# RWKV attention plus sorted mixture-of-experts kernel: reordered prologue around routing, DRAM scratch declared as plain internal tensors, and zero-filling of the dispatch buffer

A Trainium2 kernel in Tile, reviewed for correctness before it was run.

## The reference

~~~python
import numpy as np
import jax
import jax.numpy as jnp
def _softmax(x, axis=-1):
    return jax.nn.softmax(x, axis=axis)
def _gelu(x):
    return jax.nn.gelu(x, approximate=True)
def _silu(x):
    return jax.nn.silu(x)
def _sigmoid(x):
    return jax.nn.sigmoid(x)
def _layernorm(x, axis=-1, eps=1e-05):
    m = jnp.mean(x, axis=axis, keepdims=True)
    v = jnp.var(x, axis=axis, keepdims=True)
    return (x - m) / jnp.sqrt(v + eps)
def _scatter_add(tgt, idx, src, axis=0):
    return tgt.at[idx].add(src)
def _segment_sum(src, seg, n):
    return jax.ops.segment_sum(src, seg, n)
kernel_name = 'mk_prb_d1_jaxref_r4_38b7f1'
def setup_inputs(seed: int=0):
    np.random.seed(seed)
    _w = jnp.asarray
    def _L0_attn_setup():
        import jax, jax.numpy as jnp
        import numpy as np
        N_EMBD = 256
        B, T = (8, 512)
        def _wkv_scan(time_decay, time_first, k, v):
            Bn, Tn, Cn = k.shape
            kT = jnp.swapaxes(k, 0, 1)
            vT = jnp.swapaxes(v, 0, 1)
            aa0 = jnp.zeros((Bn, Cn), k.dtype)
            bb0 = jnp.zeros((Bn, Cn), k.dtype)
            pp0 = jnp.full((Bn, Cn), -10000.0, k.dtype)
            def step(carry, kv):
                aa, bb, pp = carry
                kt, vt = kv
                ww = time_first + pp
                p = jnp.maximum(pp, ww)
                e1 = jnp.exp(pp - p)
                e2 = jnp.exp(ww - p)
                wkv_t = (e1 * aa + e2 * vt) / (e1 * bb + e2 + 1e-06)
                ww2 = time_decay + pp
                p2 = jnp.maximum(pp, ww2)
                e1b = jnp.exp(pp - p2)
                e2b = jnp.exp(ww2 - p2)
                aa = e1b * aa + e2b * vt
                bb = e1b * bb + e2b
                return ((aa, bb, p2), wkv_t)
            _, wkvT = jax.lax.scan(step, (aa0, bb0, pp0), (kT, vT))
            return jnp.swapaxes(wkvT, 0, 1)
        key = jax.random.key(seed)
        ks = jax.random.split(key, 7)
        C = N_EMBD
        x = jax.random.normal(ks[0], (B, T, C), dtype=jnp.float32)
        time_decay = jnp.full((C,), -1.0, dtype=jnp.float32)
        time_first = jnp.full((C,), 0.5, dtype=jnp.float32)
        s = 1.0 / np.sqrt(C)
        key_w = jax.random.uniform(ks[1], (C, C), jnp.float32, -s, s)
        value_w = jax.random.uniform(ks[2], (C, C), jnp.float32, -s, s)
        recep_w = jax.random.uniform(ks[3], (C, C), jnp.float32, -s, s)
        out_w = jax.random.uniform(ks[4], (C, C), jnp.float32, -s, s)
        return {'x': x, 'time_decay': time_decay, 'time_first': time_first, 'key_w': key_w, 'value_w': value_w, 'recep_w': recep_w, 'out_w': out_w}
    _L0_attn_in = _L0_attn_setup()
    def _L0_ffn_setup():
        import jax, jax.numpy as jnp
        import numpy as np
        DIM = 256
        INTER = 256
        E = 8
        TOPK = 2
        ROUTE_SCALE = 1.0
        SHARED_INTER = 512
        B, S = (4, 512)
        def _moe_forward(x, gate_w, gate_b, w1, b1, w3, b3, w2, b2, ws1, bs1, ws3, bs3, ws2, bs2):
            Bq, Sq, D = x.shape
            xt = x.reshape(-1, D)
            logits = (xt @ gate_w.T + gate_b).astype(jnp.float32)
            scores = jax.nn.softmax(logits, axis=-1)
            top_w, top_i = jax.lax.top_k(scores, TOPK)
            weights = (top_w * ROUTE_SCALE).astype(x.dtype)
            gate_dense = jnp.sum(jax.nn.one_hot(top_i, E, dtype=x.dtype) * weights[..., None], axis=1)
            def expert(w1e, b1e, w3e, b3e, w2e, b2e):
                h = jax.nn.silu(xt @ w1e.T + b1e) * (xt @ w3e.T + b3e)
                return h @ w2e.T + b2e
            outs = jax.vmap(expert)(w1, b1, w3, b3, w2, b2)
            y = jnp.einsum('etd,te->td', outs, gate_dense)
            z = jax.nn.silu(xt @ ws1.T + bs1) * (xt @ ws3.T + bs3) @ ws2.T + bs2
            return (y + z).reshape(Bq, Sq, D)
        key = jax.random.key(seed)
        ks = jax.random.split(key, 10)
        def w(k, shape, scale=0.02):
            return jax.random.normal(k, shape, jnp.float32) * scale
        return {'x': jax.random.normal(ks[0], (B, S, DIM), jnp.float32), 'gate_w': w(ks[1], (E, DIM)), 'gate_b': jnp.zeros((E,), jnp.float32), 'w1': w(ks[2], (E, INTER, DIM)), 'b1': jnp.zeros((E, INTER), jnp.float32), 'w3': w(ks[3], (E, INTER, DIM)), 'b3': jnp.zeros((E, INTER), jnp.float32), 'w2': w(ks[4], (E, DIM, INTER)), 'b2': jnp.zeros((E, DIM), jnp.float32), 'ws1': w(ks[5], (SHARED_INTER, DIM)), 'bs1': jnp.zeros((SHARED_INTER,), jnp.float32), 'ws3': w(ks[6], (SHARED_INTER, DIM)), 'bs3': jnp.zeros((SHARED_INTER,), jnp.float32), 'ws2': w(ks[7], (DIM, SHARED_INTER)), 'bs2': jnp.zeros((DIM,), jnp.float32)}
    _L0_ffn_in = _L0_ffn_setup()
    _d = {'L0_attn_x': _L0_attn_in['x'], 'L0_attn_time_decay': _L0_attn_in['time_decay'], 'L0_attn_time_first': _L0_attn_in['time_first'], 'L0_attn_key_w': _L0_attn_in['key_w'], 'L0_attn_value_w': _L0_attn_in['value_w'], 'L0_attn_recep_w': _L0_attn_in['recep_w'], 'L0_attn_out_w': _L0_attn_in['out_w'], 'L0_ffn_gate_w': _L0_ffn_in['gate_w'], 'L0_ffn_gate_b': _L0_ffn_in['gate_b'], 'L0_ffn_w1': _L0_ffn_in['w1'], 'L0_ffn_b1': _L0_ffn_in['b1'], 'L0_ffn_w3': _L0_ffn_in['w3'], 'L0_ffn_b3': _L0_ffn_in['b3'], 'L0_ffn_w2': _L0_ffn_in['w2'], 'L0_ffn_b2': _L0_ffn_in['b2'], 'L0_ffn_ws1': _L0_ffn_in['ws1'], 'L0_ffn_bs1': _L0_ffn_in['bs1'], 'L0_ffn_ws3': _L0_ffn_in['ws3'], 'L0_ffn_bs3': _L0_ffn_in['bs3'], 'L0_ffn_ws2': _L0_ffn_in['ws2'], 'L0_ffn_bs2': _L0_ffn_in['bs2']}
    _x0 = _d['L0_attn_x']
    _d['L0_attn_x'] = jax.random.normal(jax.random.fold_in(jax.random.key(seed), 1), (2, 2048, 256), dtype=_x0.dtype)
    del _x0
    return _d
def reference(L0_attn_x, L0_attn_time_decay, L0_attn_time_first, L0_attn_key_w, L0_attn_value_w, L0_attn_recep_w, L0_attn_out_w, L0_ffn_gate_w, L0_ffn_gate_b, L0_ffn_w1, L0_ffn_b1, L0_ffn_w3, L0_ffn_b3, L0_ffn_w2, L0_ffn_b2, L0_ffn_ws1, L0_ffn_bs1, L0_ffn_ws3, L0_ffn_bs3, L0_ffn_ws2, L0_ffn_bs2):
    def _L0_attn_ref(x, time_decay, time_first, key_w, value_w, recep_w, out_w):
        import jax, jax.numpy as jnp
        import numpy as np
        N_EMBD = 256
        B, T = (8, 512)
        def _wkv_scan(time_decay, time_first, k, v):
            Bn, Tn, Cn = k.shape
            kT = jnp.swapaxes(k, 0, 1)
            vT = jnp.swapaxes(v, 0, 1)
            aa0 = jnp.zeros((Bn, Cn), k.dtype)
            bb0 = jnp.zeros((Bn, Cn), k.dtype)
            pp0 = jnp.full((Bn, Cn), -10000.0, k.dtype)
            def step(carry, kv):
                aa, bb, pp = carry
                kt, vt = kv
                ww = time_first + pp
                p = jnp.maximum(pp, ww)
                e1 = jnp.exp(pp - p)
                e2 = jnp.exp(ww - p)
                wkv_t = (e1 * aa + e2 * vt) / (e1 * bb + e2 + 1e-06)
                ww2 = time_decay + pp
                p2 = jnp.maximum(pp, ww2)
                e1b = jnp.exp(pp - p2)
                e2b = jnp.exp(ww2 - p2)
                aa = e1b * aa + e2b * vt
                bb = e1b * bb + e2b
                return ((aa, bb, p2), wkv_t)
            _, wkvT = jax.lax.scan(step, (aa0, bb0, pp0), (kT, vT))
            return jnp.swapaxes(wkvT, 0, 1)
        k = jnp.einsum('btc,dc->btd', x, key_w)
        v = jnp.einsum('btc,dc->btd', x, value_w)
        r = jax.nn.sigmoid(jnp.einsum('btc,dc->btd', x, recep_w))
        wkv = _wkv_scan(time_decay, time_first, k, v)
        return jnp.einsum('btc,dc->btd', r * wkv, out_w)
    def _L0_ffn_ref(x, gate_w, gate_b, w1, b1, w3, b3, w2, b2, ws1, bs1, ws3, bs3, ws2, bs2):
        import jax, jax.numpy as jnp
        import numpy as np
        DIM = 256
        INTER = 256
        E = 8
        TOPK = 2
        ROUTE_SCALE = 1.0
        SHARED_INTER = 512
        B, S = (4, 512)
        def _moe_forward(x, gate_w, gate_b, w1, b1, w3, b3, w2, b2, ws1, bs1, ws3, bs3, ws2, bs2):
            Bq, Sq, D = x.shape
            xt = x.reshape(-1, D)
            logits = (xt @ gate_w.T + gate_b).astype(jnp.float32)
            scores = jax.nn.softmax(logits, axis=-1)
            top_w, top_i = jax.lax.top_k(scores, TOPK)
            weights = (top_w * ROUTE_SCALE).astype(x.dtype)
            gate_dense = jnp.sum(jax.nn.one_hot(top_i, E, dtype=x.dtype) * weights[..., None], axis=1)
            def expert(w1e, b1e, w3e, b3e, w2e, b2e):
                h = jax.nn.silu(xt @ w1e.T + b1e) * (xt @ w3e.T + b3e)
                return h @ w2e.T + b2e
            outs = jax.vmap(expert)(w1, b1, w3, b3, w2, b2)
            y = jnp.einsum('etd,te->td', outs, gate_dense)
            z = jax.nn.silu(xt @ ws1.T + bs1) * (xt @ ws3.T + bs3) @ ws2.T + bs2
            return (y + z).reshape(Bq, Sq, D)
        return _moe_forward(x, gate_w, gate_b, w1, b1, w3, b3, w2, b2, ws1, bs1, ws3, bs3, ws2, bs2)
    x = L0_attn_x
    xn = _layernorm(x, axis=-1)
    x = x + _L0_attn_ref(xn, L0_attn_time_decay, L0_attn_time_first, L0_attn_key_w, L0_attn_value_w, L0_attn_recep_w, L0_attn_out_w) + _L0_ffn_ref(xn, L0_ffn_gate_w, L0_ffn_gate_b, L0_ffn_w1, L0_ffn_b1, L0_ffn_w3, L0_ffn_b3, L0_ffn_w2, L0_ffn_b2, L0_ffn_ws1, L0_ffn_bs1, L0_ffn_ws3, L0_ffn_bs3, L0_ffn_ws2, L0_ffn_bs2)
    return x
_drawn_inputs = setup_inputs
def setup_inputs(seed=0):
    import zlib
    import numpy as np
    out = dict(_drawn_inputs(seed))
    spreads = {'L0_attn_time_decay': (-1.0, 0.6),
     'L0_attn_time_first': (0.5, 0.6),
     'L0_ffn_gate_b': (0.0, 0.549),
     'L0_ffn_b1': (0.0, 0.8),
     'L0_ffn_b3': (0.0, 0.8),
     'L0_ffn_b2': (0.0, 1.03),
     'L0_ffn_bs1': (0.0, 0.8),
     'L0_ffn_bs3': (0.0, 0.8),
     'L0_ffn_bs2': (0.0, 0.372)}
    factors = {'L0_attn_value_w': 4.632,
     'L0_attn_recep_w': 8.0,
     'L0_attn_out_w': 4.587,
     'L0_ffn_w1': 8.0,
     'L0_ffn_w3': 8.0,
     'L0_ffn_w2': 8.0,
     'L0_ffn_ws1': 3.721,
     'L0_ffn_ws3': 4.098}
    for name, (base, spread) in spreads.items():
        noise = np.random.default_rng([zlib.crc32(name.encode()), seed]).standard_normal(out[name].shape)
        drawn = base * np.exp(spread * noise) if base else spread * noise
        out[name] = jnp.asarray(drawn.astype(out[name].dtype))
    for name, factor in factors.items():
        out[name] = (out[name] * factor).astype(out[name].dtype)
    return out
~~~

## The kernel before

This version deadlocked:

~~~text
DeadlockException: Deadlock detected!
Tile aa_1_0_705 (needed by I-706, InstTensorCopy from kernel.py::325) is waiting for a slot of tag 'aa' of pool 'one' (bufs=1); all of that tag's slots are held by aa_0_0_685.
Tile pp_1_0_809 (needed by I-810, InstTensorCopy from kernel.py::268) is waiting for a slot of tag 'pp' of pool 'one' (bufs=1); all of that tag's slots are held by pp_0_1_713.
Tile bb_1_0_826 (needed by I-827, InstTensorCopy from kernel.py::286) is waiting for a slot of tag 'bb' of pool 'one' (bufs=1); all of that tag's slots are held by bb_0_1_730.
Tile e1b_0_1_719 (needed by I-721, InstTensorTensor from kernel.py::276) is waiting for a slot of tag 'e1b' of pool 'one' (bufs=1); all of that tag's slots are held by e1b_0_0_157.
Tile e2b_0_1_720 (needed by I-723, InstTensorScalarPtr from kernel.py::278) is waiting for a slot of tag 'e2b' of pool 'one' (bufs=1); all of that tag's slots are held by e2b_0_0_158.
Tile e2_0_1_718 (needed by I-725, InstTensorScalarPtr from kernel.py::280) is waiting for a slot of tag 'e2' of pool 'one' (bufs=1); all of that tag's slots are held by e2_0_0_156.
Tile po_1_0_887 (needed by I-888, InstMatmult from kernel.py::357) is waiting for a slot of tag 'o' of pool 'ps_o' (bufs=2); all of that tag's slots are held by po_0_0_781, po_0_1_837.
[cut]
~~~

~~~python
from contextlib import ExitStack
import concourse.bass as bass
import concourse.tile as tile
from concourse import mybir
from concourse.ap import dram_disjoint_views
from concourse.bass import ts
from concourse.masks import make_identity
from concourse._compat import with_exitstack
F32 = mybir.dt.float32
I32 = mybir.dt.int32
U32 = mybir.dt.uint32
AF = mybir.ActivationFunctionType
ALU = mybir.AluOpType
AX = mybir.AxisListType
PSUM = bass.MemoryType.PSUM
DRAM = bass.MemoryType.DRAM
ENG = mybir.EngineType
P = 128
B, T, C = 2, 2048, 256
E = 8
I = 256
SI = 512
W = 512
NSTEP = T // W
NC = C // P
NT = W // P
NI = I // P
NSI = SI // P
EPS = 1e-5
NCH = B * NSTEP
G = NCH * NT
TILES = 2 * B * T // P + E - 1
V_B1, V_B3, V_BS1, V_BS3, V_TD, V_TF = 0, E * NI, 2 * E * NI, 2 * E * NI + NSI, 2 * E * NI + 2 * NSI, 2 * E * NI + 2 * NSI + NC
NV = V_TF + NC
@with_exitstack
def rwkv_moe_kernel(
    ctx: ExitStack,
    tc: tile.TileContext,
    x: bass.AP,
    vecs: bass.AP,
    w_gate: bass.AP,
    b_gate: bass.AP,
    w_attn: bass.AP,
    w_exp: bass.AP,
    b_out: bass.AP,
    w_sh13: bass.AP,
    w_sh2: bass.AP,
    out: bass.AP,
):
    nc = tc.nc
    const = ctx.enter_context(tc.tile_pool(name="const", bufs=1))
    one = ctx.enter_context(tc.tile_pool(name="one", bufs=1))
    two = ctx.enter_context(tc.tile_pool(name="two", bufs=2))
    four = ctx.enter_context(tc.tile_pool(name="four", bufs=4))
    p_x = ctx.enter_context(tc.tile_pool(name="p_x", bufs=3))
    p_rw = ctx.enter_context(tc.tile_pool(name="p_rw", bufs=6))
    p_xT = ctx.enter_context(tc.tile_pool(name="p_xT", bufs=NCH))
    p_u = ctx.enter_context(tc.tile_pool(name="p_u", bufs=12))
    dram = ctx.enter_context(tc.tile_pool(name="dram", bufs=1, space=DRAM))
    ps_h = ctx.enter_context(tc.tile_pool(name="ps_h", bufs=4, space=PSUM))
    ps_o = ctx.enter_context(tc.tile_pool(name="ps_o", bufs=2, space=PSUM))
    ps_p = ctx.enter_context(tc.tile_pool(name="ps_p", bufs=2, space=PSUM))
    def fixed(shape, name, dtype=F32):
        return const.tile(shape, dtype, tag=name, name=name)
    def u(shape, name, dtype=F32):
        return p_u.tile(shape, dtype, tag="u", name=name)
    def rows(t, c):
        return t[c % B, ts(c // B, W), :].rearrange("(n p) c -> p n c", p=P)
    def flat(t, c):
        return t[ts(c, W), :].rearrange("(n p) c -> p n c", p=P)
    def chunk(src, name):
        t = p_x.tile([P, NT, C], F32, tag="x", name=name)
        nc.sync.dma_start(t, src)
        return t
    xn_d = dram.tile([B * T, C], F32, tag="xn_d", name="xn_d")
    part_d = dram.tile([B * T, C], F32, tag="part_d", name="part_d")
    bias_d = dram.tile([2 * E * NI, P], F32, tag="bias_d", name="bias_d")
    xs_d = dram.tile([TILES * P, C], F32, tag="xs_d", name="xs_d")
    ys_d = dram.tile([TILES * P, C], F32, tag="ys_d", name="ys_d")
    xs_views = dram_disjoint_views(xs_d, 2 * G)
    vec = fixed([P, NV], "vec")
    nc.sync.dma_start(vec, vecs)
    first = {c: chunk(rows(x, c), f"x_{c}") for c in range(2)}
    wg = fixed([P, NC, E], "wg")
    nc.sync.dma_start(wg, w_gate.rearrange("p (k e) -> p k e", k=NC))
    bg = fixed([P, E], "bg")
    nc.sync.dma_start(bg, b_gate.partition_broadcast(P))
    ws13 = fixed([P, 2, NC, SI], "ws13")
    nc.sync.dma_start(ws13, w_sh13.rearrange("p (m k i) -> p m k i", m=2, k=NC))
    wa = {}
    def load_attn():
        for n, name in enumerate(("wv", "wr", "wo")):
            wa[name] = fixed([P, NC, C], name)
            nc.sync.dma_start(wa[name], w_attn[n].rearrange("p (k d) -> p k d", k=NC))
    ws2 = fixed([P, NSI, C], "ws2")
    we = fixed([P, E, 3, NC, C], "we")
    b2 = fixed([P, E, C], "b2")
    bs2 = fixed([P, C], "bs2")
    b13 = fixed([P, E, 2, I], "b13")
    def load_late():
        nc.sync.dma_start(ws2, w_sh2.rearrange("p (k d) -> p k d", k=NSI))
        nc.sync.dma_start(bs2, b_out[E, :].partition_broadcast(P))
        for e in range(E):
            nc.sync.dma_start(we[:, e], w_exp[e].rearrange("p (m k d) -> p m k d", m=3, k=NC))
            nc.sync.dma_start(b2[:, e, :], b_out[e, :].partition_broadcast(P))
    ident = fixed([P, P], "ident")
    make_identity(nc, ident)
    ones = fixed([P, P], "ones")
    nc.gpsimd.memset(ones, 1.0)
    before = fixed([P, P], "before")
    nc.gpsimd.memset(before, 1.0)
    nc.gpsimd.affine_select(
        out=before, in_=before, pattern=[[1, P]], compare_op=ALU.is_gt, fill=0.0, base=0, channel_multiplier=-1
    )
    zero = fixed([P, 1], "zero")
    nc.gpsimd.memset(zero, 0.0)
    eps = fixed([P, 1], "eps")
    nc.gpsimd.memset(eps, EPS)
    rev = fixed([P, E], "rev")
    for e in range(E):
        nc.gpsimd.memset(rev[:, e : e + 1], float(E - e))
    starts = fixed([P, TILES], "starts")
    nc.gpsimd.iota(starts, pattern=[[P, TILES]], base=0, channel_multiplier=0, allow_small_or_imprecise_dtypes=True)
    tdp = fixed([P, NC], "tdp")
    nc.vector.tensor_scalar(tdp, vec[:, V_TD : V_TD + NC], 0.0, None, ALU.max)
    st_pp = fixed([P, NC], "st_pp")
    nc.gpsimd.memset(st_pp, -10000.0)
    st_bb = fixed([P, NC], "st_bb")
    nc.gpsimd.memset(st_bb, 0.0)
    st_aa = fixed([P, B, NC], "st_aa")
    nc.gpsimd.memset(st_aa, 0.0)
    score = [fixed([P, G], f"score{w}") for w in range(2)]
    slot = [fixed([P, G], f"slot{w}", I32) for w in range(2)]
    owner = fixed([P, TILES], "owner", I32)
    xnT, rw, hid, sums = {}, {}, {}, {}
    lp = ps_o.tile([P, G, E], F32, tag="o", name="lp")
    def norm(c):
        xt = first.pop(c) if c in first else chunk(rows(x, c), f"x_{c}")
        stats = two.tile([P, NT, 6], F32, tag="stats", name=f"stats_{c}")
        mv = two.tile([P, NT, 2], F32, tag="mv", name=f"mv_{c}")
        for n in range(NT):
            nc.vector.bn_stats(stats[:, n, :], xt[:, n, :])
            nc.vector.bn_aggr(mv[:, n, :], stats[:, n, :])
        rstd = two.tile([P, NT], F32, tag="rstd", name=f"rstd_{c}")
        nc.scalar.activation(rstd, mv[:, :, 1], AF.Sqrt, bias=eps)
        nc.vector.reciprocal(rstd, rstd)
        xT = p_xT.tile([P, NC, W], F32, tag="xnT", name=f"xnT_{c}")
        xnT[c] = xT
        tp = [ps_p.tile([P, W], F32, tag="p", name=f"tp_{c}_{k}") for k in range(NC)]
        for n in range(NT):
            nc.vector.tensor_scalar(
                xt[:, n, :], xt[:, n, :], mv[:, n, 0:1], rstd[:, n : n + 1], ALU.subtract, ALU.mult
            )
            for k in range(NC):
                nc.tensor.transpose(tp[k][:, ts(n, P)], xt[:, n, ts(k, P)], ident)
        nc.sync.dma_start(flat(xn_d, c), xt)
        for k in range(NC):
            nc.scalar.copy(xT[:, k, :], tp[k])
        yield
        for n in range(NT):
            for k in range(NC):
                nc.tensor.matmul(
                    lp[:, c * NT + n, :], xT[:, k, ts(n, P)], wg[:, k, :], start=(k == 0), stop=(k == NC - 1)
                )
    def biases():
        bp = ps_p.tile([2 * E * NI, P], F32, tag="p", name="bp")
        nc.tensor.transpose(bp, vec[:, : 2 * E * NI], ident)
        bt = one.tile([2 * E * NI, P], F32, tag="bt", name="bt")
        nc.scalar.copy(bt, bp)
        nc.sync.dma_start(bias_d, bt)
        for m in range(2):
            part = bias_d[ts(m, E * NI), :].rearrange("(e i) p -> e (i p)", e=E)
            nc.sync.dma_start(b13[:, :, m, :], part.partition_broadcast(P))
    def route():
        def ge(name):
            return u([P, G, E], name)
        def over_e(a):
            return a.unsqueeze(2).to_broadcast([P, G, E])
        def small(name, shape=(P, E)):
            return one.tile(list(shape), F32, tag=name, name=name)
        revb = rev.unsqueeze(1).to_broadcast([P, G, E])
        sc, eq, one1, one2 = (ge(n) for n in ("sc", "eq", "one1", "one2"))
        both = u([P, E, G], "both")
        rest = both.rearrange("p e g -> p (e g)").rearrange("p (g e) -> p g e", e=E)
        m, q = small("m", (P, G)), small("q", (P, G))
        nc.vector.tensor_tensor(sc, lp, bg.unsqueeze(1).to_broadcast([P, G, E]), ALU.add)
        nc.vector.tensor_reduce(m, sc, AX.X, ALU.max)
        nc.vector.tensor_tensor(sc, sc, over_e(m), ALU.subtract)
        nc.scalar.activation(sc, sc, AF.Exp)
        nc.vector.tensor_reduce(q, sc, AX.X, ALU.add)
        nc.vector.reciprocal(q, q)
        nc.vector.tensor_tensor(sc, sc, over_e(q), ALU.mult)
        yield
        def best(of, which, top):
            nc.vector.tensor_reduce(top, of, AX.X, ALU.max)
            nc.vector.tensor_tensor(eq, of, over_e(top), ALU.is_equal)
            nc.vector.tensor_tensor(eq, eq, revb, ALU.mult)
            nc.vector.tensor_reduce(q, eq, AX.X, ALU.max)
            nc.vector.tensor_tensor(which, revb, over_e(q), ALU.is_equal)
        best(sc, one1, score[0])
        nc.vector.scalar_tensor_tensor(rest, one1, -2.0, sc, ALU.mult, ALU.add)
        best(rest, one2, score[1])
        yield
        nc.vector.tensor_tensor(
            both, one1.rearrange("p g e -> p e g"), one2.rearrange("p g e -> p e g"), ALU.add
        )
        run = u([P, E, G], "run")
        nc.vector.tensor_tensor_scan(
            run.rearrange("p e g -> p (e g)"), both.rearrange("p e g -> p (e g)"),
            zero.to_broadcast([P, E * G]), 0.0, ALU.add, ALU.add,
        )
        last = small("last")
        nc.vector.tensor_copy(last, run[:, :, G - 1])
        cp = ps_p.tile([P, 2, E], F32, tag="p", name="cp")
        nc.tensor.matmul(cp[:, 0, :], ones, last, start=True, stop=True)
        nc.tensor.matmul(cp[:, 1, :], before, last, start=True, stop=True)
        upto = small("upto", (P, 3, E))
        nc.vector.tensor_copy(upto[:, :2, :], cp)
        nc.vector.tensor_copy(upto[:, 2, :], last)
        each = small("each", (P, 3, E))
        nc.vector.tensor_copy(each[:, :, 0:1], upto[:, :, 0:1])
        nc.vector.tensor_tensor(each[:, :, 1:], upto[:, :, 1:], upto[:, :, : E - 1], ALU.subtract)
        room_i = one.tile([P, E], I32, tag="room_i", name="room_i")
        nc.vector.tensor_scalar(room_i, each[:, 0, :], float(P - 1), None, ALU.add)
        nc.vector.tensor_scalar(room_i, room_i, 7, 7, ALU.logical_shift_right, ALU.logical_shift_left)
        room = small("room")
        nc.vector.tensor_copy(room, room_i)
        end = small("end")
        nc.vector.tensor_tensor_scan(end, room, zero.to_broadcast([P, E]), 0.0, ALU.add, ALU.add)
        off = small("off")
        nc.vector.tensor_tensor(off, end, room, ALU.subtract)
        nc.vector.tensor_tensor(off, off, each[:, 1, :], ALU.add)
        nc.vector.tensor_tensor(off, off, upto[:, 2, :], ALU.subtract)
        nc.vector.tensor_tensor(off, off, each[:, 2, :], ALU.add)
        nc.vector.tensor_scalar(off, off, -1.0, None, ALU.add)
        nc.vector.tensor_tensor(run, run, off.unsqueeze(2).to_broadcast([P, E, G]), ALU.add)
        for which, to in zip((one1, one2), slot):
            nc.vector.tensor_tensor(eq, which, run.rearrange("p e g -> p g e"), ALU.mult)
            nc.vector.tensor_reduce(q, eq, AX.X, ALU.add)
            nc.vector.tensor_copy(to, q)
        yield
        past = p_x.tile([P, TILES, E], F32, tag="x", name="past")
        nc.vector.tensor_tensor(
            past, end.unsqueeze(1).to_broadcast([P, TILES, E]),
            starts.unsqueeze(2).to_broadcast([P, TILES, E]), ALU.is_le,
        )
        count = small("count", (P, TILES))
        nc.vector.tensor_reduce(count, past, AX.X, ALU.add)
        nc.vector.tensor_scalar(owner, count, float(E - 1), None, ALU.min)
    def scatter(c):
        xt = chunk(flat(xn_d, c), f"xr_{c}")
        for n in range(NT):
            g = c * NT + n
            for w in range(2):
                nc.gpsimd.indirect_dma_start(
                    out=xs_views[2 * g + w],
                    out_offset=bass.IndirectOffsetOnAxis(ap=slot[w][:, g : g + 1], axis=0),
                    in_=xt[:, n, :],
                    in_offset=None,
                )
            if n % 2:
                yield
    def decay(s, c):
        td, tf = vec[:, V_TD + c : V_TD + c + 1], vec[:, V_TF + c : V_TF + c + 1]
        def wide(name, cols=W):
            return one.tile([P, cols], F32, tag=name, name=f"{name}_{s}_{c}")
        pp = wide("pp", W + 1)
        nc.gpsimd.tensor_copy(pp[:, 0:1], st_pp[:, c : c + 1])
        nc.vector.tensor_tensor_scan(
            pp[:, 1:], tdp[:, c : c + 1].to_broadcast([P, W]), zero.to_broadcast([P, W]),
            pp[:, 0:1], ALU.add, ALU.add,
        )
        nc.gpsimd.tensor_copy(st_pp[:, c : c + 1], pp[:, W:])
        was, now = pp[:, :W], pp[:, 1:]
        e1, e2, e1b, e2b = wide("e1"), wide("e2"), wide("e1b"), wide("e2b")
        nc.gpsimd.tensor_tensor(e1b, was, now, ALU.subtract)
        nc.scalar.activation(e1b, e1b, AF.Exp)
        nc.vector.scalar_tensor_tensor(e2b, was, td, now, ALU.add, ALU.subtract)
        nc.scalar.activation(e2b, e2b, AF.Exp)
        nc.vector.scalar_tensor_tensor(e2, was, tf, was, ALU.add, ALU.subtract)
        nc.gpsimd.tensor_scalar(e1, e2, 0.0, None, ALU.max)
        nc.scalar.activation(e1, e1, AF.Exp, scale=-1.0)
        nc.gpsimd.tensor_scalar(e2, e2, 0.0, None, ALU.min)
        nc.scalar.activation(e2, e2, AF.Exp)
        bb = wide("bb", W + 1)
        nc.gpsimd.tensor_copy(bb[:, 0:1], st_bb[:, c : c + 1])
        nc.vector.tensor_tensor_scan(bb[:, 1:], e1b, e2b, bb[:, 0:1], ALU.mult, ALU.add)
        nc.gpsimd.tensor_copy(st_bb[:, c : c + 1], bb[:, W:])
        den = wide("den")
        nc.gpsimd.tensor_tensor(den, e1, bb[:, :W], ALU.mult)
        nc.vector.tensor_tensor(den, den, e2, ALU.add)
        nc.vector.tensor_scalar(den, den, 1e-6, None, ALU.add)
        nc.vector.reciprocal(den, den)
        nc.vector.scalar_tensor_tensor(e1, e1, 0.5, den, ALU.mult, ALU.mult)
        nc.vector.scalar_tensor_tensor(e2, e2, 0.5, den, ALU.mult, ALU.mult)
        return e1, e2, e1b, e2b
    decays = {}
    def attention(s):
        for ch in range(NC):
            if (s, ch) not in decays:
                decays[s, ch] = decay(s, ch)
                yield
            of_state, of_v, e1b, e2b = decays.pop((s, ch))
            for b in range(B):
                c = B * s + b
                def wide(name, cols=W):
                    return one.tile([P, cols], F32, tag=name, name=f"{name}_{c}_{ch}")
                vr = []
                for name in ("wv", "wr"):
                    pt = ps_p.tile([P, W], F32, tag="p", name=f"{name}p_{c}_{ch}")
                    for k in range(NC):
                        nc.tensor.matmul(
                            pt, wa[name][:, k, ts(ch, P)], xnT[c][:, k, :], start=(k == 0), stop=(k == NC - 1)
                        )
                    vr.append(pt)
                v, r = vr
                uu = wide("uu")
                nc.vector.tensor_tensor(uu, e2b, v, ALU.mult)
                wkv = wide("wkv")
                nc.vector.tensor_tensor(wkv, of_v, v, ALU.mult)
                th = wide("th")
                nc.scalar.activation(th, r, AF.Tanh, scale=0.5)
                aa = wide("aa", W + 1)
                state = st_aa[:, b, ch : ch + 1]
                nc.gpsimd.tensor_copy(aa[:, 0:1], state)
                nc.vector.tensor_tensor_scan(aa[:, 1:], e1b, uu, aa[:, 0:1], ALU.mult, ALU.add)
                nc.gpsimd.tensor_copy(state, aa[:, W:])
                nc.gpsimd.tensor_tensor(aa[:, :W], aa[:, :W], of_state, ALU.mult)
                nc.gpsimd.tensor_tensor(wkv, wkv, aa[:, :W], ALU.add)
                rw[c, ch] = p_rw.tile([P, W], F32, tag="rw", name=f"rw_{c}_{ch}")
                nc.vector.scalar_tensor_tensor(rw[c, ch], th, 1.0, wkv, ALU.add, ALU.mult)
                yield
    def hidden(c, i):
        pts = []
        for m in range(2):
            pt = ps_h.tile([P, W], F32, tag="h", name=f"p{m}_{c}_{i}")
            for k in range(NC):
                nc.tensor.matmul(
                    pt, ws13[:, m, k, ts(i, P)], xnT[c][:, k, :], start=(k == 0), stop=(k == NC - 1)
                )
            pts.append(pt)
        si = u([P, W], f"si_{c}_{i}")
        nc.scalar.activation(si, pts[0], AF.Silu, bias=vec[:, V_BS1 + i : V_BS1 + i + 1])
        nc.vector.scalar_tensor_tensor(si, pts[1], vec[:, V_BS3 + i : V_BS3 + i + 1], si, ALU.add, ALU.mult)
        hid[c, i] = si
    def base(c):
        t = chunk(rows(x, c), f"xb_{c}")
        nc.gpsimd.tensor_tensor(t, t, bs2.unsqueeze(1).to_broadcast([P, NT, C]), ALU.add)
        sums[c] = t
    def dense_out(c):
        terms = [(hid.pop((c, i)), ws2[:, i, :]) for i in range(NSI)]
        terms += [(rw.pop((c, ch)), wa["wo"][:, ch, :]) for ch in range(NC)]
        for half in range(NT // 2):
            po = ps_o.tile([P, 2, C], F32, tag="o", name=f"po_{c}_{half}")
            for j in range(2):
                for i, (l, r) in enumerate(terms):
                    nc.tensor.matmul(
                        po[:, j, :], l[:, ts(2 * half + j, P)], r, start=(i == 0), stop=(i == len(terms) - 1)
                    )
            both = sums[c][:, 2 * half : 2 * half + 2, :]
            nc.vector.tensor_tensor(both, po, both, ALU.add)
            yield
    rowsT, sorted_rows, acts, hidT, results = {}, {}, {}, {}, {}
    which = {}
    def tile_rows(j):
        if j % 2 == 0:
            n = min(2, TILES - j)
            t = u([P, n, C], f"xs_{j}")
            nc.sync.dma_start(t, xs_d[j * P : (j + n) * P, :].rearrange("(n p) c -> p n c", p=P))
            sorted_rows[j // 2] = t
        t = sorted_rows[j // 2]
        tp = ps_p.tile([P, NC, P], F32, tag="p", name=f"xsp_{j}")
        for k in range(NC):
            nc.tensor.transpose(tp[:, k, :], t[:, j % 2, ts(k, P)], ident)
        xT = two.tile([P, NC, P], F32, tag="xsT", name=f"xsT_{j}")
        nc.scalar.copy(xT, tp)
        rowsT[j] = xT
    def tile_hidden(j):
        ev = nc.values_load(
            owner[0:1, j : j + 1], engines=[ENG.PE, ENG.DVE], min_val=0, max_val=E - 1,
            skip_runtime_bounds_check_because="a count of experts, held to the last one",
        )
        which[j] = ev
        xT = rowsT.pop(j)
        ph = ps_h.tile([P, 2, I], F32, tag="h", name=f"ph_{j}")
        for k in range(NC):
            nc.tensor.matmul(
                ph, xT[:, k, :], we[:, bass.ds(ev, 1), 0:2, k, :], start=(k == 0), stop=(k == NC - 1)
            )
        h = u([P, 2, I], f"h_{j}")
        nc.vector.tensor_tensor(h, ph, b13[:, bass.ds(ev, 1), :, :], ALU.add)
        si = two.tile([P, I], F32, tag="sis", name=f"sis_{j}")
        nc.scalar.activation(si, h[:, 0, :], AF.Silu)
        nc.vector.tensor_tensor(si, si, h[:, 1, :], ALU.mult)
        acts[j] = si
    def tile_hiddenT(j):
        si = acts.pop(j)
        tp = ps_p.tile([P, NI, P], F32, tag="p", name=f"hsp_{j}")
        for i in range(NI):
            nc.tensor.transpose(tp[:, i, :], si[:, ts(i, P)], ident)
        hT = two.tile([P, NI, P], F32, tag="hsT", name=f"hsT_{j}")
        nc.scalar.copy(hT, tp)
        hidT[j] = hT
    def tile_out(j):
        ev, hT = which.pop(j), hidT.pop(j)
        po = ps_o.tile([P, C], F32, tag="o", name=f"pos_{j}")
        for i in range(NI):
            nc.tensor.matmul(po, hT[:, i, :], we[:, bass.ds(ev, 1), 2, i, :], start=(i == 0), stop=(i == NI - 1))
        n = min(2, TILES - j // 2 * 2)
        if j % 2 == 0:
            results[j // 2] = u([P, n, C], f"ys_{j}")
        y = results[j // 2]
        nc.vector.tensor_tensor(y[:, j % 2, :], po, b2[:, bass.ds(ev, 1), :], ALU.add)
        if j % 2 == n - 1:
            j0 = j // 2 * 2
            nc.sync.dma_start(ys_d[j0 * P : (j0 + n) * P, :].rearrange("(n p) c -> p n c", p=P), y)
    def combine(c):
        for n in range(NT):
            g = c * NT + n
            for w in range(2):
                y = four.tile([P, C], F32, tag="y", name=f"y_{g}_{w}")
                nc.gpsimd.indirect_dma_start(
                    out=y, out_offset=None, in_=ys_d,
                    in_offset=bass.IndirectOffsetOnAxis(ap=slot[w][:, g : g + 1], axis=0),
                )
                nc.vector.scalar_tensor_tensor(
                    sums[c][:, n, :], y, score[w][:, g : g + 1], sums[c][:, n, :], ALU.mult, ALU.add
                )
            yield
    FIRST = 5
    def chain(*gens):
        for gen in gens:
            yield from gen
    def drain(gen):
        for _ in gen:
            pass
    def norms(chunks):
        for c in chunks:
            yield from norm(c)
            yield
    decays[0, 0] = decay(0, 0)
    drain(norms(range(2)))
    early = chain(norms(range(2, NCH)), route())
    for c in range(2):
        for i in range(NSI):
            hidden(c, i)
            next(early, None)
            next(early, None)
        if c == 0:
            load_attn()
            load_late()
    drain(early)
    biases()
    base(0)
    drain(attention(0))
    scat = chain(*(scatter(c) for c in range(NCH)))
    att = chain(attention(1), attention(2))
    for c in range(FIRST):
        if c >= B:
            for i in range(NSI):
                hidden(c, i)
                next(att, None)
                next(scat, None)
        for _ in dense_out(c):
            next(scat, None)
            if c < B:
                next(att, None)
        nc.sync.dma_start(flat(part_d, c), sums.pop(c))
        if c + 1 < FIRST:
            base(c + 1)
    drain(scat)
    drain(att)
    att = attention(NSTEP - 1)
    tile_rows(0)
    tile_rows(1)
    for j in range(TILES + 2):
        if j < TILES:
            tile_hidden(j)
        if j >= 2:
            tile_out(j - 2)
        if j + 2 < TILES:
            tile_rows(j + 2)
        if 1 <= j <= TILES:
            tile_hiddenT(j - 1)
        if j % 12 == 6:
            next(att, None)
    drain(att)
    def finish(c):
        if c < FIRST:
            sums[c] = chunk(flat(part_d, c), f"part_{c}")
        else:
            base(c)
        yield from combine(c)
        if c < FIRST:
            nc.sync.dma_start(rows(out, c), sums.pop(c))
    late = [c for c in range(FIRST, NCH)]
    fin = chain(*(finish(c) for c in (5, 0, 6, 1, 7, 2, 3, 4)))
    for c in late:
        for i in range(NSI):
            hidden(c, i)
            next(fin, None)
            next(fin, None)
        for _ in dense_out(c):
            pass
        nc.sync.dma_start(rows(out, c), sums.pop(c))
    drain(fin)
def kernel(**inputs):
    import numpy as _np
    import concourse.bacc as _bacc
    import concourse.tile as _tile
    from concourse import mybir as _mybir
    from concourse.bass_utils import run_bass_kernel_spmd as _run
    a = {name: _np.asarray(v) for name, v in inputs.items()}
    attn = {n: a[f"L0_attn_{n}"] for n in ("x", "time_decay", "time_first", "value_w", "recep_w", "out_w")}
    ffn = {n[len("L0_ffn_") :]: v for n, v in a.items() if n.startswith("L0_ffn_")}
    def weights(w):
        o, i = w.shape
        return w.T.reshape(i // P, P, o).transpose(1, 0, 2).reshape(P, -1)
    def columns(v):
        return v.reshape(-1, P).T
    cat = _np.concatenate
    arrays = {
        "x": attn["x"],
        "vecs": cat(
            [columns(v) for v in (ffn["b1"], ffn["b3"], ffn["bs1"], ffn["bs3"], attn["time_decay"], attn["time_first"])],
            axis=1,
        ),
        "w_gate": weights(ffn["gate_w"]),
        "b_gate": ffn["gate_b"],
        "w_attn": _np.stack([weights(attn[n]) for n in ("value_w", "recep_w", "out_w")]),
        "w_exp": _np.stack(
            [cat([weights(ffn[n][e]) for n in ("w1", "w3", "w2")], axis=1) for e in range(E)]
        ),
        "b_out": cat([ffn["b2"], ffn["bs2"][None, :]], axis=0),
        "w_sh13": cat([weights(ffn["ws1"]), weights(ffn["ws3"])], axis=1),
        "w_sh2": weights(ffn["ws2"]),
    }
    nc = _bacc.Bacc("TRN2", target_bir_lowering=False, num_devices=1)
    fed, args = {}, []
    for name, v in arrays.items():
        v = _np.ascontiguousarray(v)
        fed[f"in_{name}_dram"] = v
        args.append(nc.dram_tensor(f"in_{name}_dram", v.shape, _mybir.dt.from_np(v.dtype), kind="ExternalInput").ap())
    args.append(nc.dram_tensor("out_0_dram", (B, T, C), F32, kind="ExternalOutput").ap())
    with _tile.TileContext(nc) as tc:
        rwkv_moe_kernel(tc, *args)
    r = _run(nc, [fed], core_ids=[0])
    return r.results[0]["out_0_dram"]
~~~

## The change

The kernel computes layer norm, an RWKV scan, a shared MLP and a top-2 mixture of experts. Tokens are scattered into expert-sorted 128-row tiles in DRAM, processed tile by tile, and gathered back. This change issues six shared-MLP steps beside the norms, finishes routing, and only then issues the last two, so that routing's temporaries fit in the twelve-slot `u` pool. The five scratch buffers become internal DRAM tensors, and `clear()` zero-fills `xs_d` so that padding rows hold defined data.

~~~diff
--- before.py
+++ after.py
@@ -12,9 +12,8 @@
 AF = mybir.ActivationFunctionType
 ALU = mybir.AluOpType
 AX = mybir.AxisListType
 PSUM = bass.MemoryType.PSUM
-DRAM = bass.MemoryType.DRAM
 ENG = mybir.EngineType
 P = 128
 B, T, C = 2, 2048, 256
 E = 8
@@ -55,9 +54,8 @@
     p_x = ctx.enter_context(tc.tile_pool(name="p_x", bufs=3))
     p_rw = ctx.enter_context(tc.tile_pool(name="p_rw", bufs=6))
     p_xT = ctx.enter_context(tc.tile_pool(name="p_xT", bufs=NCH))
     p_u = ctx.enter_context(tc.tile_pool(name="p_u", bufs=12))
-    dram = ctx.enter_context(tc.tile_pool(name="dram", bufs=1, space=DRAM))
     ps_h = ctx.enter_context(tc.tile_pool(name="ps_h", bufs=4, space=PSUM))
     ps_o = ctx.enter_context(tc.tile_pool(name="ps_o", bufs=2, space=PSUM))
     ps_p = ctx.enter_context(tc.tile_pool(name="ps_p", bufs=2, space=PSUM))
     def fixed(shape, name, dtype=F32):
@@ -71,13 +69,13 @@
     def chunk(src, name):
         t = p_x.tile([P, NT, C], F32, tag="x", name=name)
         nc.sync.dma_start(t, src)
         return t
-    xn_d = dram.tile([B * T, C], F32, tag="xn_d", name="xn_d")
-    part_d = dram.tile([B * T, C], F32, tag="part_d", name="part_d")
-    bias_d = dram.tile([2 * E * NI, P], F32, tag="bias_d", name="bias_d")
-    xs_d = dram.tile([TILES * P, C], F32, tag="xs_d", name="xs_d")
-    ys_d = dram.tile([TILES * P, C], F32, tag="ys_d", name="ys_d")
+    xn_d = nc.dram_tensor("xn_d", [B * T, C], F32, kind="Internal").ap()
+    part_d = nc.dram_tensor("part_d", [B * T, C], F32, kind="Internal").ap()
+    bias_d = nc.dram_tensor("bias_d", [2 * E * NI, P], F32, kind="Internal").ap()
+    xs_d = nc.dram_tensor("xs_d", [TILES * P, C], F32, kind="Internal").ap()
+    ys_d = nc.dram_tensor("ys_d", [TILES * P, C], F32, kind="Internal").ap()
     xs_views = dram_disjoint_views(xs_d, 2 * G)
     vec = fixed([P, NV], "vec")
     nc.sync.dma_start(vec, vecs)
     first = {c: chunk(rows(x, c), f"x_{c}") for c in range(2)}
@@ -96,8 +94,17 @@
     we = fixed([P, E, 3, NC, C], "we")
     b2 = fixed([P, E, C], "b2")
     bs2 = fixed([P, C], "bs2")
     b13 = fixed([P, E, 2, I], "b13")
+    def clear():
+        none = four.tile([P, C], F32, tag="y", name="none")
+        nc.gpsimd.memset(none, 0.0)
+        for j in range(0, TILES, 8):
+            n = min(8, TILES - j)
+            nc.sync.dma_start(
+                xs_d[j * P : (j + n) * P, :].rearrange("(p n) c -> p n c", p=P),
+                none.unsqueeze(1).to_broadcast([P, n, C]),
+            )
     def load_late():
         nc.sync.dma_start(ws2, w_sh2.rearrange("p (k d) -> p k d", k=NSI))
         nc.sync.dma_start(bs2, b_out[E, :].partition_broadcast(P))
         for e in range(E):
@@ -440,17 +447,19 @@
             yield
     decays[0, 0] = decay(0, 0)
     drain(norms(range(2)))
     early = chain(norms(range(2, NCH)), route())
-    for c in range(2):
-        for i in range(NSI):
-            hidden(c, i)
-            next(early, None)
-            next(early, None)
-        if c == 0:
+    for i in range(6):
+        hidden(i // NSI, i % NSI)
+        next(early, None)
+        next(early, None)
+        if i == 3:
             load_attn()
             load_late()
+            clear()
     drain(early)
+    hidden(1, 2)
+    hidden(1, 3)
     biases()
     base(0)
     drain(attention(0))
     scat = chain(*(scatter(c) for c in range(NCH)))
~~~

## The check

The check is the build for the chip, then a run in the instruction-level simulator with its race detector on. The run must end, and the outputs must be finite and agree with the reference within bounds. The ways it can end:

A. it passes
B. a data race: two accesses to the same memory (SBUF, PSUM or DRAM) that nothing orders, a PSUM bank conflict among them
C. a semaphore race: a wait that different increments can meet, or an increment or clear that is not ordered with a wait and can change what the wait sees
D. deadlock or hang: instructions wait on each other for ever, whether the build finds the cycle, the simulator stops, or the run times out
E. NaN or inf turns up in an output or on the way
F. wrong values: finite, but they differ from the reference by more than the check allows
G. a read of memory that was never written or still holds another tile's data, or an access out of bounds
H. the build refuses the kernel: no space, an operand or instruction that the hardware rules do not allow, or a check of the builder such as low-precision accumulation
I. the chip stops the program with an error

## The review, before the run

**Cause of the earlier deadlock.** Before the change, seven `si` tiles, then routing's `sc, eq, one1, one2, both`, then `si_1_3`, came ahead of `run` in tag `u`. With `sc` freed, 8 `si` plus `eq, one1, one2, both` held all 12 slots. `run` waited for `dense_out(0)`, which needs attention's PSUM tiles. Those come after `cp` in tag `p`, and `cp` needs `run`. That closes the cycle.

**After the change.** The 12 `next(early)` calls cover exactly norms 2 to 7, at two per chunk. `drain(early)` then runs `route()` with 6 `si` live. Its six tiles reach at most 12, even counting `sc`. `hidden(1, 2)` and `hidden(1, 3)` take slots that routing has released.

**Other tags, walked in program order**
- `rw` (6): after `hidden(3, *)` the live tiles are 3_0, 3_1, 4_0, 5_0, 4_1, 5_1, exactly six. In the expert loop, 5_0 and 5_1 plus four from `attention(3)` make six. `j % 12 == 6` fires six times, matching the six yields.
- `x` (3): one `sums` chunk plus one `xr`, or two `sums` chunks in the tail. The 16 scatter steps are used up at c=3.
- `o` (2): `lp` is released by the first routing op before any `po`.
- `p` (2): `tp`, `cp`, `bp`, the v/r pair and the expert transposes each free before the next pair.
- `xsT`, `sis`, `hsT` (2): each consumer precedes the third allocation.
- `one` (1): `decay(0, 1)` follows both readers of `decays[0, 0]`. `none` shares tag `y` and is free long before `combine`.

Each tag is first written in code order and program order is feasible, so no slot cycle remains.

**Space.** PSUM uses 4+2+2 = 8 banks. SBUF comes to about 212,800 bytes per partition, against the roughly 208 KiB (212,992 bytes) the Trainium skill's SBUF page calls usable. It is tight but unchanged, since `none` adds no tag.

**PSUM accumulation.** Several groups share a bank in `lp`, and two in `po` and `cp`, but each finishes before the next `start`. A start clears bits, not data (the skill's PSUM page).

**Uninitialised reads.** Padding rows of `xs_d` are now written. `clear()` covers 8×8+7 = 71 tiles, which is `TILES`. The zero-step read is on the source side. The odd last tile (j=70, n=1) is loaded and stored correctly, so all of `ys_d` is written before the gathers.

**Routing arithmetic.** `off + run` gives expert start, plus lower-partition count, plus in-partition rank, minus one. Counts are exact integers in fp32. Ceilings sum to at most 64+7 tiles. `rest = sc - 2*one1` excludes the first choice.

**Attention numerics.** `k` is unused in the reference scan. `(was + td) - now` rounds as the reference does near -10000. The 0.5 factors with `tanh + 1` give the sigmoid.

**Least trusted place: DRAM ordering.** `xn_d`, `bias_d`, `part_d`, `xs_d` and `ys_d` no longer come from a pool. No line orders `nc.sync.dma_start(bias_d, bt)` before the `b13` reads, or `flat(xn_d, c)` written in `norm` before `scatter`. All of it rests on dependency tracking of plain DRAM tensors.

The sharper case is `xs_views = dram_disjoint_views(xs_d, 2 * G)`. Three phases touch the same bytes: zero-fill through `xs_d`, 64 scatters through views, then `tile_rows` reads through `xs_d`. The views must be independent of each other yet ordered against their parent. The rows are disjoint by construction, and a helper for DRAM views makes sense only if plain DRAM accesses are tracked. That makes ordering probable, but no shown line proves it.

**Second doubt.** The 71 `values_load` calls depend only on `owner`, so they could be hoisted and lengthen register lifetimes. `which` keeps each value only two trips in program order.

Chances: A 0.55, B 0.17, C 0.01, D 0.06, E 0.02, F 0.05, G 0.05, H 0.08, I 0.01.

Forecast: A

## The result

The version passed the check. It also gave the right result on a Trainium2 chip.

## Why

**The slot cycle of the earlier version.** In the old prologue, six shared-MLP steps used up the twelve `next(early, None)` calls that the norms of chunks 2 to 7 need. `hidden(1, 2)` followed, and then routing wrote `sc`, `eq`, `one1`, `one2` and `both`. Seven `si` tiles plus five made twelve in tag `u`. `si_1_3` came next and could take only the slot of `sc`.

`run` came after that in code order, so it was the waiter. Its holders were eight `si` tiles plus `eq`, `one1`, `one2` and `both`, all written earlier. Of the four routing tiles, `eq`, `one1` and `one2` are used again after `run` is first written, and `both` is read by the instruction that first writes it. The `si` tiles are read in `dense_out`, which also needs `rw` from attention. Attention's PSUM tiles come after `cp` in tag `p`, and `cp` multiplies `last`, a copy from `run`.

The printed lines fit. `aa_0_0` precedes `aa_1_0` in code and still holds the slot that `aa_1_0` wants. `po_0_0` and `po_0_1` precede `po_1_0` and hold both `o` slots; their first terms come from `hid`, so they could start without `rw` but not finish. The list is cut, and the lines for `u` and `p` are not among those printed.

**Why the new order is free of it.** `for i in range(6):` makes exactly twelve `next` calls, which ends the norms. `drain(early)` then runs the whole of `route()` with six `si` live. Routing's six `u` tiles make twelve, so nothing waits. `hidden(1, 2)` and `hidden(1, 3)` now follow routing and take slots it released. With `range(7)`, `run` would still have found a slot once `sc` was released; with `range(8)` the old cycle returns (neither run). By hand count, SBUF use is within a few hundred bytes of 212,992, so a further 2,048-byte `u` slot would not fit that figure.

**The padding rows.** `xs_d` has 71 × 128 = 9,088 rows and the scatters write 8,192. Whatever the routing, 896 rows get no token, and `tile_rows` loads them all. `clear()` writes 8 × 8 + 7 = 71 tiles, so each load finds defined bytes. A loop ending one step short would have left the last seven tiles unfilled (not run).

**The order in DRAM.** Zero-fill goes out on `nc.sync`, the scatters on `nc.gpsimd`, and the loads on `nc.sync` again. These transfers are not ordered by queue position, so each step must wait on completion of the one before. A zero-fill that landed after a scatter would replace a token's row with zeros. The kernel writes no wait itself. The pass under the race detector, with right values, shows that the order was present here, including between `xs_views` and `xs_d`. The same holds for `xn_d`, `bias_d`, `part_d` and `ys_d`.

**PSUM groups.** Several groups share a bank in `lp`, `po` and `cp`. In each loop the contraction index is innermost, so a group ends before the next `start`. With that index outermost, a later `start` would clear the earlier group's bits and its partial sum would be overwritten (not run).

**Numerics.** `nc.vector.scalar_tensor_tensor(e2b, was, td, now, ALU.add, ALU.subtract)` keeps the reference's order of rounding near -10000. Folding it to `td` would change the values (not run).

**Not settled.** No run separates the three changes. Whether the move from pool tiles to `kind="Internal"` tensors was needed, and by what means the views are ordered against their parent, is not shown.

## On a chip

The values of a simulator run come from one timing of the transfers, while the DMA page of the Trainium skill says that the ordering a kernel author has between transfers is the completion semaphore, so a missing wait that the race detector did not report could still show on a chip. Here the chip also gave the right result, which supports the order but does not prove it for every timing.

## The review in hindsight

The forecast was right. The deciding step was the slot count: "`drain(early)` then runs `route()` with 6 `si` live. Its six tiles reach at most 12". It rests on matching twelve `next` calls to the six remaining norms, and it accounts for the earlier deadlock with the same numbers.

The count of `clear()`, "8×8+7 = 71 tiles", closed the uninitialised read in the same way.

The review named DRAM ordering as the least trusted place and gave a race 0.17. No printed line could close that doubt, and the review said so. The inference that ordering was "probable" turned out to hold.

One thing was left open that the code partly answers. The doubt about `values_load` lifetimes gave program-order lifetimes but no limit on registers, so it stayed a guess; the pass settles it for this build only.

## What to carry to other kernels

When the steps of generators are interleaved, count how many `next` calls each phase consumes and list the live tiles of each tag at that point; moving two steps past a phase can remove a cycle without adding a slot. When rows are scattered into a padded buffer that is later read whole, compare rows written with rows read, and see that the difference holds defined data. A fill of the whole buffer writes the same bytes as the scatter, so check what makes the scatter wait for the fill to complete, since sharing or splitting queues does not.
